# A change to a kernel

A Trainium2 kernel in Tile for eight cores. Each change is traced through the code before it is run; then its result is given, and at the end why.

## The inputs

From the reference program:

~~~python
kernel_name = 'mk_seq_preln_d1_jaxref_r4_f66671'
~~~

The reference program's inputs, by name, type and shape, before any split over the cores:

~~~text
L0_attn_x: bfloat16 [2, 2048, 256]
L0_attn_Wq: bfloat16 [256, 256]
L0_attn_bq: bfloat16 [256]
L0_attn_Wk: bfloat16 [256, 256]
L0_attn_bk: bfloat16 [256]
L0_attn_Wv: bfloat16 [256, 256]
L0_attn_bv: bfloat16 [256]
L0_attn_Wo: bfloat16 [256, 256]
L0_attn_bo: bfloat16 [256]
L0_ffn_w_gate: bfloat16 [704, 256]
L0_ffn_w_up: bfloat16 [704, 256]
L0_ffn_w_down: bfloat16 [256, 704]
~~~

## The kernel

This version passes the check below.

~~~python
import math
import numpy as np
import ml_dtypes
import concourse.bass as bass
import concourse.tile as tile
from concourse import mybir
from concourse.libnrt import get_dma_mask_from_physical, logical_to_physical_core_id
BF = mybir.dt.bfloat16
F32 = mybir.dt.float32
I32 = mybir.dt.int32
I16 = mybir.dt.int16
OP = mybir.AluOpType
AF = mybir.ActivationFunctionType
AX = mybir.AxisListType
POOL = mybir.EngineType.Pool
T = 2048
D = 256
NB = 4
GROUP8 = [list(range(8))]
def input_shard_spec():
    return {
        "L0_attn_x": ("core_a", None, None),
        "L0_attn_Wq": (("core_b", "hbm"), None),
        "L0_attn_Wk": (("core_b", "hbm"), None),
        "L0_attn_Wv": (("core_b", "hbm"), None),
        "L0_attn_bq": (("core_b", "hbm"),),
        "L0_attn_bk": (("core_b", "hbm"),),
        "L0_attn_bv": (("core_b", "hbm"),),
        "L0_ffn_w_gate": (("core_a", "core_b", "hbm"), None),
        "L0_ffn_w_up": (("core_a", "core_b", "hbm"), None),
        "L0_ffn_w_down": (("core_a", "core_b", "hbm"), None),
    }
def _consts():
    bf = ml_dtypes.bfloat16
    ident = np.eye(128, dtype=np.float32)
    perm = np.zeros((128, 128), np.float32)
    fold = np.zeros((128, 128), np.float32)
    for h in range(4):
        for r in range(16):
            perm[h * 16 + r, 32 * h + r] = 1.0
            if r < 8:
                perm[h * 16 + r + 8, 32 * h + 16 + r] = -1.0
            else:
                perm[h * 16 + r - 8, 32 * h + 16 + r] = 1.0
            fold[32 * h + r, 32 * h + r] = 1.0
            fold[32 * h + 16 + r, 32 * h + r] = 1.0
    hb = np.zeros((128, 4), np.float32)
    for i in range(64):
        hb[i, i // 16] = 1.0 / 16
    e0 = np.zeros((128, 128), np.float32)
    e0[0] = 1.0
    kk, qq = np.meshgrid(np.arange(128), np.arange(128), indexing="ij")
    neg = np.where(kk > qq, -1e6, 0.0)
    zer = np.zeros((128, 128), np.float32)
    cb = np.concatenate([ident, perm, fold, e0, neg, zer, hb], axis=1).astype(bf)
    pos = np.arange(1, T + 1, dtype=np.float64)
    theta = 2500.0 ** (-2.0 * np.arange(8) / 16)
    rope = np.zeros((128, T), np.float64)
    for h in range(4):
        for r in range(16):
            rope[32 * h + r] = np.cos(pos * theta[r % 8])
            rope[32 * h + 16 + r] = np.sin(pos * theta[r % 8])
    g = -4 * 0.55 * np.sqrt(2 * np.log(pos)) / 3
    cf = np.zeros((128, 20), np.float32)
    cf[:, :16] = g.reshape(16, 128).T
    cf[16::32, 16] = 1.0
    cf[:, 17] = -0.5
    for h in range(4):
        cf[32 * h : 32 * h + 32, 18 + h % 2] = 1.0
    return cb, rope.astype(bf), cf
class _Counted:
    def __init__(self, eng, kind):
        self._eng, self._kind, self.ns = eng, kind, 0.0
    def take(self):
        ns, self.ns = self.ns, 0.0
        return ns
    def __getattr__(self, name):
        fn = getattr(self._eng, name)
        def call(*args, **kw):
            o = kw.get("out", args[0] if args else None)
            src = kw.get("in_", kw.get("in0", kw.get("rhs", o)))
            n = src.free_size() if self._kind == "pe" else max(o.free_size(), src.free_size())
            if self._kind == "pe":
                self.ns += 0.52 * (128 if name == "transpose" else n) + 5
            else:
                psum = src.space == bass.MemoryType.PSUM
                rate = 1.05
                if name == "tensor_copy" and src.dtype == BF:
                    rate = 0.52
                elif name in ("tensor_scalar", "scalar_tensor_tensor") and psum:
                    rate = 1.16
                elif name in ("tensor_scalar", "tensor_single_scalar") and src.dtype != F32:
                    rate = 0.4
                elif name == "tensor_tensor" and src.dtype == BF and kw["in1"].dtype == BF:
                    rate = 0.52 if kw["in1"].ndim == 3 and kw["in1"].shape[1] != n // 16 else 0.8
                self.ns += 68 + rate * n
            return fn(*args, **kw)
        return call
DV = -1
class _Thread:
    def __init__(self, gen, ready=0.0):
        self.gen, self.ready, self.dve_only = gen, ready, False
def kernel(tc, ins, outs):
    nc = tc.nc
    V = _Counted(nc.vector, "dve")
    PE = _Counted(nc.tensor, "pe")
    out = outs[0]
    x = ins["L0_attn_x"]
    cb_np, rope_np, cf_np = _consts()
    cb_d = nc.inline_tensor(cb_np, name="cb")
    rope_d = nc.inline_tensor(rope_np, name="rope")
    cf_d = nc.inline_tensor(cf_np, name="cf")
    pid = nc.sync.partition_id()
    tok0 = (pid & 3) * 128
    with (
        tc.sbuf_pool(name="const", bufs=1) as cp,
        tc.sbuf_pool(name="work", bufs=2) as wp,
        tc.sbuf_pool(name="pp", bufs=6) as pp,
        tc.psum_pool(name="psS", bufs=2) as psS,
        tc.psum_pool(name="psO", bufs=1) as psO,
        tc.psum_pool(name="psM", bufs=3) as psM,
    ):
        cb = cp.tile([128, 772], BF, name="cb_s")
        rope = cp.tile([128, T], BF, name="rope_s")
        cf = cp.tile([128, 20], F32, name="cf_s")
        xt = [cp.tile([128, 4, D], BF, name=f"xt{j}") for j in range(NB)]
        xres = cp.tile([128, NB, D], BF, name="xres")
        wnat = cp.tile([64, 3, D], BF, name="wnat")
        brow = cp.tile([128, 128], BF, name="brow")
        bcol = cp.tile([64, 2], BF, name="bcol")
        bo_r = cp.tile([128, D], BF, name="bo_r")
        xrb = cp.tile([128, NB, D], F32, name="xrb")
        wo_n = cp.tile([128, 2, 256], BF, name="wo_n")
        wt = cp.tile([128, 688], BF, name="wt")
        ct = cp.tile([128, 16, 128], BF, name="ct")
        vx = [cp.tile([128, 4, 4, 32], BF, name=f"vx{j}") for j in range(NB)]
        qT = [[cp.tile([128, 512], BF, name=f"qT{j}{w}") for w in range(2)] for j in range(NB)]
        kT = [cp.tile([128, 512], BF, name=f"kT{j}") for j in range(NB)]
        yall = [cp.tile([128, D], BF, name=f"yall{j}") for j in range(NB)]
        oall = [cp.tile([128, 8, D], BF, name=f"oall{j}") for j in range(NB)]
        wall = cp.tile([128, 8, 608], BF, name="wall")
        piece = cp.tile([128, 608], BF, name="piece")
        ident = cb[:, 0:128]
        perm = cb[0:64, 128:256]
        fold = cb[:, 256:384]
        e0 = cb[:, 384:512]
        neg = cb[:, 512:640]
        zer = cb[:, 640:768]
        hb = cb[0:64, 768:772]
        nhalf = cf[:, 17:18]
        def xblk(j):
            return x[0, j * 512 : (j + 1) * 512, :].rearrange("(t p) f -> p t f", p=128)
        nc.vector.memset(brow[:], 0.0)
        nc.sync.dma_start(out=xt[0][:], in_=xblk(0))
        nc.scalar.dma_start(out=cb[:], in_=cb_d[:])
        for i, n in enumerate(("q", "k", "v")):
            nc.scalar.dma_start(out=wnat[:, i, :], in_=ins[f"L0_attn_W{n}"][:, :])
        nc.sync.dma_start(out=cf[:], in_=cf_d[:])
        for i, n in enumerate(("q", "k")):
            nc.sync.dma_start(
                out=bcol[:, i : i + 1], in_=ins[f"L0_attn_b{n}"][:].rearrange("(p o) -> p o", o=1)
            )
        nc.sync.dma_start(out=brow[0:1, 0:64], in_=ins["L0_attn_bv"][:].rearrange("(o p) -> o p", o=1))
        nc.sync.dma_start(out=brow[0:1, 64:128], in_=ins["L0_attn_bq"][:].rearrange("(o p) -> o p", o=1))
        nc.sync.dma_start(out=rope[:, 0:512], in_=rope_d[:, 0:512])
        nc.sync.dma_start(out=xt[1][:], in_=xblk(1))
        nc.sync.dma_start(out=rope[:, 512:T], in_=rope_d[:, 512:T])
        nc.sync.dma_start(out=xt[2][:], in_=xblk(2))
        nc.sync.dma_start(out=xt[3][:], in_=xblk(3))
        nc.gpsimd.memset(wt[64:128, 0:512], 0.0)
        nc.sync.dma_start(out=wt[0:88, 0:256], in_=ins["L0_ffn_w_gate"][:, :])
        nc.sync.dma_start(out=wt[0:88, 256:512], in_=ins["L0_ffn_w_up"][:, :])
        nc.sync.dma_start(
            out=wt[:, 512:688], in_=ins["L0_ffn_w_down"][:, :].rearrange("r (c k) -> (r c) k", c=4)
        )
        nc.sync.dma_start(
            out=wo_n[:], in_=ins["L0_attn_Wo"][:, :].rearrange("(a p) f -> p a f", p=128)
        )
        nc.sync.dma_start(
            out=bo_r[:], in_=ins["L0_attn_bo"][:].rearrange("(o p) -> o p", o=1).to_broadcast([128, D])
        )
        for j in range(NB):
            nc.sync.dma_start(out=xres[:, j, :], in_=x[0, bass.ds(tok0 + j * 512, 128), :])
        nc.gpsimd.memset(ct[:, 0:4, :], 0.0)
        for j in range(NB):
            nc.gpsimd.memset(vx[j][:], 1.0)
        nc.gpsimd.memset(ct[:, 4:16, :], 0.0)
        with tc.collective(
            replica_groups=GROUP8,
            shared_outs=[wall[:], *[t[:] for t in yall], *[t[:] for t in oall]],
            sems=1 + 2 * NB,
        ) as cc:
            wsem, ysem, osem = cc.sems[0], cc.sems[1 : 1 + NB], cc.sems[1 + NB :]
            obank = {}
            olist = {}
            pend = []
            def stats(src, n, tag):
                st = wp.tile([128, n, 6], F32, name=f"st{tag}")
                mv = wp.tile([128, n, 2], F32, name=f"mv{tag}")
                for t in range(n):
                    V.bn_stats(out=st[:, t, :], in_=src[:, t, :])
                for t in range(n):
                    V.bn_aggr(out=mv[:, t, :], in_=st[:, t, :])
                return mv
            def rstd(mv, n, tag):
                ve = wp.tile([128, n], F32, name=f"ve{tag}")
                nc.gpsimd.tensor_scalar(
                    out=ve[:], in0=mv[:, :, 1], scalar1=1e-5, scalar2=1.0, op0=OP.add, op1=OP.mult
                )
                rs = wp.tile([128, n], F32, name=f"rs{tag}")
                nc.gpsimd.tensor_tensor(out=rs[:], in0=ve[:], in1=nhalf.to_broadcast([128, n]), op=OP.pow)
                return rs
            def normed(src, mv, rs, n, xh):
                for t in range(n):
                    V.tensor_scalar(
                        out=xh[:, t, :], in0=src[:, t, :], scalar1=mv[:, t, 0:1], scalar2=rs[:, t : t + 1],
                        op0=OP.subtract, op1=OP.mult,
                    )
            wqk = cp.tile([128, 2, 2, 128], BF, name="wqk")
            wvq = cp.tile([128, 2, 128], BF, name="wvq")
            bext = cp.tile([128, 8], F32, name="bext")
            gk = cp.tile([128, 16, 4], F32, name="gk")
            def proj_weights():
                p1 = psM.tile([128, 2, 2, 128], F32, name="m")
                for i in range(2):
                    for kt in range(2):
                        PE.matmul(
                            p1[:, i, kt, :], lhsT=wnat[:, i, kt * 128 : kt * 128 + 128], rhs=perm,
                            start=True, stop=True,
                        )
                nc.scalar.copy(out=wqk[:], in_=p1[:])
                p2 = psM.tile([128, 2, 2, 64], F32, name="m")
                for kt in range(2):
                    for w, i in ((0, 2), (1, 0)):
                        PE.matmul(
                            p2[:, kt, w, :], lhsT=wnat[:, i, kt * 128 : kt * 128 + 128],
                            rhs=ident[0:64, 0:64], start=True, stop=True,
                        )
                nc.scalar.copy(out=wvq[:].rearrange("p k (w o) -> p k w o", w=2), in_=p2[:])
                kl1 = wp.tile([64, 1], F32, name="kl1")
                V.tensor_reduce(
                    out=kl1[:], in_=wnat[:, 1, :], axis=AX.X, op=OP.add, apply_absolute_value=True
                )
                kab = wp.tile([64, 1], F32, name="kab")
                V.tensor_reduce(
                    out=kab[:], in_=bcol[:, 1:2], axis=AX.X, op=OP.max, apply_absolute_value=True
                )
                kv = wp.tile([64, 1], BF, name="kv")
                V.scalar_tensor_tensor(
                    out=kv[:], in0=kl1[:], scalar=1.2533 / 16, in1=kab[:], op0=OP.mult, op1=OP.add
                )
                p3 = psM.tile([128, 8], F32, name="m")
                for i in range(2):
                    PE.matmul(
                        p3[:, i : i + 1], lhsT=perm, rhs=bcol[:, i : i + 1], start=True, stop=True
                    )
                PE.matmul(
                    p3[:, 4:8], lhsT=kv[:, 0:1].to_broadcast([64, 128]), rhs=hb, start=True, stop=True
                )
                V.tensor_copy(out=bext[:, 0:2], in_=p3[:, 0:2])
                V.tensor_copy(out=bext[:, 4:8], in_=p3[:, 4:8])
                V.tensor_tensor(
                    out=gk[:],
                    in0=cf[:, 0:16].unsqueeze(2).to_broadcast([128, 16, 4]),
                    in1=bext[:, 4:8].unsqueeze(1).to_broadcast([128, 16, 4]),
                    op=OP.mult,
                )
            def project(j, act):
                mv = stats(xt[j], 4, "a")
                rs = rstd(mv, 4, "a")
                yield 1450
                xh = wp.tile([128, 4, D], BF, name="xh")
                normed(xt[j], mv, rs, 4, xh)
                yield
                xT = [wp.tile([128, 512], BF, name=f"xT{kt}") for kt in range(2)]
                if act:
                    both = psS.tile([128, 2, 1024], BF, name="s")
                    pt = [both[:, 0, 0:512], both[:, 1, 0:512]]
                else:
                    both = psM.tile([128, 2, 512], BF, name="m")
                    pt = [both[:, 0, :], both[:, 1, :]]
                for t in range(4):
                    for kt in range(2):
                        PE.transpose(
                            pt[kt][:, t * 128 : t * 128 + 128], xh[:, t, kt * 128 : kt * 128 + 128], ident
                        )
                if act:
                    nc.scalar.copy(out=xT[0][:], in_=pt[0])
                else:
                    V.tensor_copy(out=xT[0][:], in_=pt[0])
                V.tensor_copy(out=xT[1][:], in_=pt[1])
                yield
                def token_major(c0):
                    pv = psM.tile([128, 4, 64], F32, name="m")
                    for t in range(4):
                        for kt in range(2):
                            PE.matmul(
                                pv[:, t, :], lhsT=xT[kt][:, t * 128 : t * 128 + 128],
                                rhs=wvq[:, kt, c0 : c0 + 64], start=(kt == 0), stop=False,
                            )
                        PE.matmul(pv[:, t, :], lhsT=e0, rhs=brow[:, c0 : c0 + 64], start=False, stop=True)
                    return pv[:].rearrange("p t (h d) -> p t h d", h=4)
                pq = token_major(64)
                qm = wp.tile([128, 4, 4], F32, name="qm")
                V.tensor_reduce(out=qm[:], in_=pq, axis=AX.X, op=OP.max, apply_absolute_value=True)
                V.tensor_tensor(
                    out=ct[:, 4 * j : 4 * j + 4, 16::32], in0=qm[:], in1=gk[:, 4 * j : 4 * j + 4, :], op=OP.mult
                )
                if not act:
                    yield
                trs = {}
                for i in (1, 0):
                    pq = psM.tile([128, 512], F32, name="m")
                    for kt in range(2):
                        PE.matmul(pq[:], lhsT=wqk[:, i, kt, :], rhs=xT[kt][:], start=(kt == 0), stop=(kt == 1))
                    trs[i] = wp.tile([128, 512], BF, name=f"tr{i}")
                    V.scalar_tensor_tensor(
                        out=trs[i][:], in0=pq[:], scalar=bext[:, i : i + 1],
                        in1=rope[:, j * 512 : j * 512 + 512], op0=OP.add, op1=OP.mult,
                    )
                    if i == 1 or not act:
                        yield
                pf = psM.tile([128, 512], F32, name="m")
                PE.matmul(pf[:], lhsT=fold, rhs=trs[1][:], start=True, stop=True)
                if act:
                    nc.scalar.activation(out=kT[j][:], in_=pf[:], func=AF.Identity, bias=cf[:, 16:17])
                else:
                    V.tensor_scalar(out=kT[j][:], in0=pf[:], scalar1=cf[:, 16:17], scalar2=None, op0=OP.add)
                yield
                pf = psM.tile([128, 512], F32, name="m")
                PE.matmul(pf[:], lhsT=fold, rhs=trs[0][:], start=True, stop=False)
                for t in range(4):
                    PE.matmul(
                        pf[:, t * 128 : t * 128 + 128], lhsT=ct[:, 4 * j + t, :], rhs=ident,
                        start=False, stop=(t == 3),
                    )
                if act:
                    nc.scalar.activation(out=qT[j][0][:], in_=pf[:], func=AF.Copy, scale=cf[:, 18:19])
                for w in range(1 if act else 0, 2):
                    V.tensor_scalar(
                        out=qT[j][w][:], in0=pf[:], scalar1=cf[:, 18 + w : 19 + w], scalar2=None, op0=OP.mult
                    )
                yield
                pv = token_major(0)
                if act:
                    nc.scalar.copy(out=vx[j][:, :, :, 0:16], in_=pv)
                else:
                    V.tensor_copy(out=vx[j][:, :, :, 0:16], in_=pv)
                yield
            def scores(j, kt, p):
                q0 = max(0, (kt - 4 * j) * 128)
                s = psS.tile([128, 2, 512], F32, name="s")
                for hh in range(2):
                    r = 64 * hh
                    PE.matmul(
                        s[:, hh, q0:512],
                        lhsT=kT[kt // 4][r : r + 64, (kt % 4) * 128 : (kt % 4) * 128 + 128],
                        rhs=qT[j][p][r : r + 64, q0:512], start=True, stop=(kt < 4 * j), tile_position=(r, 0),
                        skip_group_check=True,
                    )
                if kt >= 4 * j:
                    for hh in range(2):
                        PE.matmul(
                            s[:, hh, q0 : q0 + 128], lhsT=ident, rhs=neg, start=False, stop=True,
                            skip_group_check=True,
                        )
                pr = pp.tile([128, 2, 512], BF, name="p")
                def exp():
                    nc.scalar.activation(out=pr[:, :, q0:512], in_=s[:, :, q0:512], func=AF.Exp, scale=0.25)
                return pr, exp
            def av():
                j, kt, prs = pend.pop(0)
                q0 = max(0, (kt - 4 * j) * 128)
                last = kt == 4 * j + 3
                if kt == 0:
                    obank[j] = psO.tile([128, 512], F32, name="o")
                o = obank[j]
                for h in range(4):
                    PE.matmul(
                        o[32 * h : 32 * h + 32, q0:512], lhsT=vx[kt // 4][:, kt % 4, h, :],
                        rhs=prs[h % 2][0][:, h // 2, q0:512], start=(kt == 0), stop=last,
                        tile_position=(0, 32 * h), skip_group_check=True,
                    )
                if not last:
                    PE.matmul(
                        o[0:32, 256:512], lhsT=zer[:, 0:32], rhs=cb[:, 0:256], start=False, stop=False,
                        tile_position=(0, 0), skip_group_check=True,
                    )
                if last:
                    urgent.append(_Thread(ynorm(j), clk["pe"] + 500))
            def ynorm(j):
                o = obank[j]
                oT = wp.tile([128, 512], BF, name="oT")
                if j == NB - 1:
                    nc.scalar.copy(out=oT[:, 0:256], in_=o[:, 0:256])
                    V.tensor_copy(out=oT[:, 256:512], in_=o[:, 256:512])
                else:
                    V.tensor_copy(out=oT[:], in_=o[:])
                yield
                po = psM.tile([128, 4, 128], BF, name="m")
                for qt in range(4):
                    PE.transpose(po[:, qt, :], oT[:, qt * 128 : qt * 128 + 128], ident)
                of = po[:].rearrange("p a (h d) -> p (a h) d", d=32)
                rl = wp.tile([128, 16], F32, name="rl")
                V.reciprocal(out=rl[:], in_=of[:, :, 16])
                y = wp.tile([128, 4, 64], BF, name="y")
                V.tensor_tensor(
                    out=y[:].rearrange("p a (h d) -> p (a h) d", d=16), in0=of[:, :, 0:16],
                    in1=rl[:].unsqueeze(2).to_broadcast([128, 16, 16]), op=OP.mult,
                )
                send_y(j, y)
                ysent.add(j)
                yield
            def targets(arm, ranks):
                res = []
                for r in ranks:
                    phys = logical_to_physical_core_id(arm.logical - arm.logical % 8 + r, arm.node_id_4)
                    res.append((phys % 8, get_dma_mask_from_physical(int(arm) % 128, phys)))
                return res
            def send_y(j, y):
                for arm in tc.SwitchCoreId([POOL], n=128):
                    me = arm.logical % 8
                    b, g = me // 4, me % 4
                    tr = []
                    for s, (pnc, _) in enumerate(targets(arm, [4 * b + s for s in range(4)])):
                        tr.append(
                            bass.RemoteDMATransfer(
                                dma_engine_mask=0xF << (4 * ((s - g) % 4)),
                                src=y[:, s, :],
                                dst=bass.Dst(
                                    yall[j][:, g * 64 : g * 64 + 64], rid=arm.pa.rid, pnc=pnc, write_sem=ysem[j].sem
                                ),
                            )
                        )
                    cc.remote_dma_fused(tr)
                cc.wait_inc(ysem[j], 16, acquire=[yall[j][:]])
            def send_o(j):
                ot = olist[j]
                for arm in tc.SwitchCoreId([POOL, mybir.EngineType.SP], n=128):
                    me = arm.logical % 8
                    ((pnc, mask),) = targets(arm, [0])
                    cc.remote_dma(
                        oall[j][:, me, :], ot[:], remote_sem=osem[j], pid=pnc, routing_id=arm.pa.rid,
                        dma_engine_mask=mask,
                    )
                    if me == 0:
                        total = 0
                        for r in range(8):
                            pr = logical_to_physical_core_id(arm.logical + r, arm.node_id_4)
                            total += bin(get_dma_mask_from_physical(pr, int(arm) % 128)).count("1")
                        cc.wait_inc(osem[j], total, acquire=[oall[j][:]])
                        for b in range(2):
                            nc.sync.dma_start(
                                out=out[b, j * 512 : j * 512 + 512, :].rearrange("(g p) f -> p g f", g=4),
                                in_=oall[j][:, 4 * b : 4 * b + 4, :],
                            )
            def quant_exact(src, nb, dst):
                v = src.rearrange("p (n e) -> p n e", e=16)
                am = wp.tile([128, nb], F32, name="wam")
                V.tensor_reduce(out=am[:], in_=v, axis=AX.X, op=OP.max, apply_absolute_value=True)
                sc = wp.tile([128, nb], F32, name="wsc")
                V.tensor_scalar(
                    out=sc[:], in0=am[:], scalar1=1.0 / 6, scalar2=1e-12, op0=OP.mult, op1=OP.max
                )
                inv = wp.tile([128, nb], F32, name="winv")
                V.reciprocal(out=inv[:], in_=sc[:])
                V.tensor_scalar(
                    out=inv[:], in0=inv[:], scalar1=1.0 - 2.0**-22, scalar2=None, op0=OP.mult
                )
                xn = wp.tile([128, nb, 16], F32, name="wxn")
                yield DV
                V.tensor_tensor(
                    out=xn[:], in0=v, in1=inv[:].unsqueeze(2).to_broadcast([128, nb, 16]), op=OP.mult
                )
                ex = wp.tile([128, nb, 16], F32, name="wex")
                V.tensor_single_scalar(
                    out=ex[:].bitcast(I32), in_=xn[:].bitcast(I32), scalar=0x7F800000, op=OP.bitwise_and
                )
                yield DV
                V.tensor_scalar(
                    out=ex[:], in0=ex[:], scalar1=1.0, scalar2=1.5 * 2.0**22, op0=OP.max, op1=OP.mult
                )
                V.tensor_tensor(out=xn[:], in0=xn[:], in1=ex[:], op=OP.add)
                yield DV
                V.tensor_tensor(out=xn[:], in0=xn[:], in1=ex[:], op=OP.subtract)
                V.tensor_tensor(
                    out=dst.rearrange("p (n e) -> p n e", e=16), in0=xn[:],
                    in1=sc[:].unsqueeze(2).to_broadcast([128, nb, 16]), op=OP.mult,
                )
            def quant(src, nb, dst, tag):
                v = src.rearrange("p (n e) -> p n e", e=16)
                am = wp.tile([128, nb], F32, name=f"am{tag}")
                V.tensor_reduce(out=am[:], in_=v, axis=AX.X, op=OP.max, apply_absolute_value=True)
                yield DV
                sc = wp.tile([128, nb], BF, name=f"sc{tag}")
                V.tensor_scalar(
                    out=sc[:], in0=am[:], scalar1=1.0 / 6, scalar2=1e-12, op0=OP.mult, op1=OP.max
                )
                inv = wp.tile([128, nb], BF, name=f"inv{tag}")
                yield DV
                with nc.allow_low_precision(reason="the block scale multiplies bf16 data"):
                    V.reciprocal(out=inv[:], in_=sc[:])
                yield DV
                xn = wp.tile([128, nb, 16], BF, name=f"xn{tag}")
                V.tensor_tensor(
                    out=xn[:], in0=v, in1=inv[:].unsqueeze(2).to_broadcast([128, nb, 16]), op=OP.mult
                )
                yield DV
                ex = wp.tile([128, nb, 16], BF, name=f"ex{tag}")
                V.tensor_single_scalar(
                    out=ex[:].bitcast(I16), in_=xn[:].bitcast(I16), scalar=0x7F80, op=OP.bitwise_and
                )
                yield DV
                V.tensor_scalar(
                    out=ex[:], in0=ex[:], scalar1=1.0, scalar2=96.0, op0=OP.max, op1=OP.mult
                )
                yield DV
                V.tensor_tensor(out=xn[:], in0=xn[:], in1=ex[:], op=OP.add)
                yield DV
                V.tensor_tensor(out=xn[:], in0=xn[:], in1=ex[:], op=OP.subtract)
                yield DV
                V.tensor_tensor(
                    out=dst.rearrange("p (n e) -> p n e", e=16), in0=xn[:],
                    in1=sc[:].unsqueeze(2).to_broadcast([128, nb, 16]), op=OP.mult,
                )
            def ffn_weights():
                wq = cp.tile([128, 688], BF, name="wq")
                yield from quant_exact(wt[:], 43, wq[:])
                yield
                pt = psM.tile([128, 4, 128], BF, name="m")
                for i in range(4):
                    PE.transpose(pt[:, i, 0:88], wq[0:88, i * 128 : i * 128 + 128], ident[0:88, 0:88])
                V.tensor_copy(
                    out=piece[:, 0:352].rearrange("p (i o) -> p i o", i=4), in_=pt[:, :, 0:88]
                )
                yield
                pd = psM.tile([128, 2, 128], BF, name="m")
                for hf in range(2):
                    PE.transpose(pd[0:88, hf, :], wq[:, 512 + hf * 88 : 600 + hf * 88], ident)
                nc.gpsimd.memset(piece[64:128, 352:608], 0.0)
                for hf in range(2):
                    V.tensor_copy(
                        out=piece[0:88, 352 + hf * 128 : 480 + hf * 128].rearrange("p (c r) -> p c r", c=4),
                        in_=pd[0:88, hf, :].rearrange("p (r c) -> p c r", c=4),
                    )
                inc = cc.remote_dma_broadcast_einops(
                    wall[:], piece[:], remote_sem=wsem, repeat="R p f -> S p R f"
                )
                cc.wait_inc(wsem, inc, acquire=[wall[:]])
                yield
            woT = cp.tile([128, 2, D], BF, name="woT")
            def wo_prep():
                po = psM.tile([128, 2, 2, 128], BF, name="m")
                for kt in range(2):
                    for a in range(2):
                        PE.transpose(po[:, kt, a, :], wo_n[:, a, kt * 128 : kt * 128 + 128], ident)
                V.tensor_copy(out=woT[:].rearrange("p k (a o) -> p k a o", a=2), in_=po[:])
                nc.gpsimd.tensor_tensor(
                    out=xrb[:], in0=xres[:], in1=bo_r[:].unsqueeze(1).to_broadcast([128, NB, D]), op=OP.add
                )
                yield
            def evac2(dst, src, both):
                if both:
                    nc.scalar.copy(out=dst[:, 0, :], in_=src[:, 0, :])
                    V.tensor_copy(out=dst[:, 1, :], in_=src[:, 1, :])
                else:
                    V.tensor_copy(out=dst[:], in_=src[:])
            def ffn(j):
                act = j == NB - 1
                while j not in ysent or len(live) > 1:
                    yield 300
                live.add(j)
                yield 2500 if not act else 0
                py = psM.tile([128, 2, 128], BF, name="m")
                for kt in range(2):
                    PE.transpose(py[:, kt, :], yall[j][:, kt * 128 : kt * 128 + 128], ident)
                yT = wp.tile([128, 2, 128], BF, name="yT")
                evac2(yT, py, act)
                yield
                po = psM.tile([128, D], F32, name="m")
                for kt in range(2):
                    PE.matmul(po[:], lhsT=yT[:, kt, :], rhs=woT[:, kt, :], start=(kt == 0), stop=(kt == 1))
                x1 = wp.tile([128, 1, D], F32, name="x1")
                V.tensor_tensor(out=x1[:, 0, :], in0=po[:], in1=xrb[:, j, :], op=OP.add)
                x2 = wp.tile([128, 1, D], BF, name="x2")
                mv = stats(x1, 1, "b")
                rs = rstd(mv, 1, "b")
                yield 1000
                normed(x1, mv, rs, 1, x2)
                x2q = wp.tile([128, D], BF, name="x2q")
                yield from quant(x2[:, 0, :], 16, x2q[:], "x")
                yield
                pt = psM.tile([128, 2, 128], BF, name="m")
                for kt in range(2):
                    PE.transpose(pt[:, kt, :], x2q[:, kt * 128 : kt * 128 + 128], ident)
                x2T = wp.tile([128, 2, 128], BF, name="x2T")
                evac2(x2T, pt, act)
                yield
                h = wp.tile([128, 704], BF, name="h")
                while "gu" in held:
                    yield 300
                held.add("gu")
                for hf in range(2):
                    gu = []
                    for w in range(2):
                        pg = psM.tile([128, 4, 88], F32, name="m")
                        for kt in range(2):
                            o0 = w * 176 + kt * 88
                            PE.matmul(
                                pg[:], lhsT=x2T[:, kt, :], rhs=wall[:, 4 * hf : 4 * hf + 4, o0 : o0 + 88],
                                start=(kt == 0), stop=(kt == 1),
                            )
                        gu.append(pg[:].rearrange("p r i -> p (r i)"))
                    if not act:
                        yield
                    th = wp.tile([128, 352], F32, name="th")
                    nc.scalar.activation(out=th[:], in_=gu[0], func=AF.Tanh, scale=0.5)
                    if not act:
                        yield 500
                    u1 = wp.tile([128, 352], F32, name="u1")
                    V.scalar_tensor_tensor(
                        out=u1[:], in0=th[:], scalar=1.0, in1=gu[1], op0=OP.add, op1=OP.mult
                    )
                    V.scalar_tensor_tensor(
                        out=h[:, hf * 352 : hf * 352 + 352], in0=u1[:], scalar=0.5, in1=gu[0],
                        op0=OP.mult, op1=OP.mult,
                    )
                    if not act:
                        yield
                held.discard("gu")
                hq = wp.tile([128, 704], BF, name="hq")
                yield from quant(h[:], 44, hq[:], "h")
                yield
                ph = psM.tile([128, 8, 128], BF, name="m")
                for r in range(8):
                    PE.transpose(ph[0:88, r, :], hq[:, r * 88 : r * 88 + 88], ident)
                hT = wp.tile([88, 8, 128], BF, name="hT")
                if act:
                    nc.scalar.copy(out=hT[:, 0:3, :], in_=ph[0:88, 0:3, :])
                    V.tensor_copy(out=hT[:, 3:8, :], in_=ph[0:88, 3:8, :])
                else:
                    V.tensor_copy(out=hT[:], in_=ph[0:88, :, :])
                yield
                pd = psM.tile([128, 8, 32], F32, name="m")
                for t in range(8):
                    c, hf = t // 2, t % 2
                    o0 = 352 + hf * 128 + c * 32
                    PE.matmul(
                        pd[:], lhsT=hT[:, t, :], rhs=wall[0:88, :, o0 : o0 + 32], start=(t == 0), stop=(t == 7)
                    )
                ot = wp.tile([128, D], BF, name=f"ot{j}")
                V.tensor_tensor(
                    out=ot[:], in0=x1[:, 0, :], in1=pd[:].rearrange("p r o -> p (r o)"), op=OP.add
                )
                olist[j] = ot
                send_o(j)
                live.discard(j)
                yield
            ysent, live = set(), set()
            late = [None]
            clk = {"act": 0.0, "act0": 0.0, "pe": 0.0, "dve": 0.0, "mode": ""}
            held = set()
            urgent = []
            queue = []
            def step(only=None):
                for lst in (urgent, queue):
                    for th in lst:
                        if only is not None:
                            if th not in only:
                                continue
                        elif clk["dve"] > clk["pe"] + 900:
                            continue
                        elif th.ready > (max(clk["dve"], clk["pe"]) if th.dve_only else clk["pe"]):
                            continue
                        V.take(), PE.take()
                        try:
                            extra = next(th.gen) or 0
                            th.dve_only = extra == DV
                            extra = max(extra, 0)
                        except StopIteration:
                            lst.remove(th)
                            return True
                        pe, dve = PE.take(), V.take()
                        if pe:
                            clk["pe"] = max(clk["pe"], th.ready) + pe + (0 if clk["mode"] == "full" else 109)
                            clk["mode"] = "full"
                        if dve:
                            clk["dve"] = max(clk["dve"], th.ready, clk["pe"] + 250 if pe else 0) + dve
                        th.ready = max(th.ready, clk["dve"], clk["pe"] + 250 if pe else 0) + 130 + extra
                        return True
                return False
            def drain(threads):
                live_ = lambda: [t for t in threads if t in urgent or t in queue]
                while live_():
                    first = min(live_(), key=lambda t: t.ready)
                    if first.ready > (max(clk["dve"], clk["pe"]) if first.dve_only else clk["pe"]) + 100:
                        now = clk["pe"]
                        if step():
                            continue
                        ready = [t.ready for t in urgent + queue if t.ready > now] + [clk["dve"] - 700]
                        clk["pe"] = max(now + 50, min(first.ready, *[r for r in ready if r > now] or [first.ready]))
                        continue
                    step([first])
            def start(gen):
                th = _Thread(gen, clk["pe"])
                queue.append(th)
                return th
            def attention(j):
                for kt in range(4 * j + 4):
                    prs = []
                    for p in range(2):
                        PE.take()
                        prs.append(scores(j, kt, p))
                        prev, late[0] = late[0], prs[-1]
                        q0 = max(0, (kt - 4 * j) * 128)
                        clk["pe"] = max(clk["pe"], clk["act0"] + 100) + (0 if clk["mode"] == "row" else 109)
                        clk["pe"] += 0.52 * (512 - q0) + (220 if kt >= 4 * j else 0)
                        clk["mode"] = "full" if kt >= 4 * j else "row"
                        clk["act0"] = clk["act"]
                        clk["act"] = max(clk["act"], clk["pe"] + 250) + 51 + 0.833 * 2 * (512 - q0)
                        if p == 1:
                            if pend:
                                av()
                                clk["pe"] += 500
                                clk["mode"] = "col"
                            pend.append((j, kt, prs))
                        while clk["pe"] < clk["act0"] + 150 and step():
                            pass
                        if prev is not None:
                            prev[1]()
            with tc.manual_schedule():
                warm = wp.tile([128, 1], F32, name="warm")
                V.memset(warm[:], 0.0)
                nc.scalar.activation(out=warm[:], in_=warm[:], func=AF.Exp)
                p0 = start(project(0, True))
                step([p0])
                p1 = start(project(1, True))
                step([p1])
                proj_weights()
                w = [start(ffn_weights()), start(wo_prep())]
                drain([p0])
                attention(0)
                drain([p1])
                p2 = start(project(2, False))
                queue.insert(0, queue.pop())
                attention(1)
                drain([p2])
                p3 = start(project(3, False))
                queue.insert(0, queue.pop())
                f = [start(ffn(j)) for j in range(3)]
                attention(2)
                drain([p3])
                attention(3)
                late[0][1]()
                av()
                drain(urgent[:])
                drain(f)
                drain([start(ffn(3))])
~~~

## The check

Each version is built for the chip and then run in the instruction-level simulator with its race detector on. The run must end, and the outputs must be finite and agree with the reference within bounds. A version can fail by a data race, a semaphore race, a deadlock, NaN or inf, wrong values, a read of memory that it has not written, or a refusal by the build. The simulator fills memory that was never written with NaN and refuses most reads of bytes that still belong to an earlier tile. Tile gives a tile its slot at its first write; tiles of one tag take their slots in the order in which the code first writes them, while other ready work may be reordered; a deadlock over slots is found when the kernel is built.

## Change 1, to the kernel above

~~~diff
--- before.py
+++ after.py
@@ -67,7 +67,8 @@
     cf[:, 17] = -0.5
     for h in range(4):
         cf[32 * h : 32 * h + 32, 18 + h % 2] = 1.0
-    return cb, rope.astype(bf), cf
+    first = np.concatenate([cb, cf.view(np.uint16).view(bf), rope[:, 0:512].astype(bf)], axis=1)
+    return first, rope[:, 512:].astype(bf)
 class _Counted:
     def __init__(self, eng, kind):
         self._eng, self._kind, self.ns = eng, kind, 0.0
@@ -106,10 +107,9 @@
     PE = _Counted(nc.tensor, "pe")
     out = outs[0]
     x = ins["L0_attn_x"]
-    cb_np, rope_np, cf_np = _consts()
+    cb_np, rope_np = _consts()
     cb_d = nc.inline_tensor(cb_np, name="cb")
     rope_d = nc.inline_tensor(rope_np, name="rope")
-    cf_d = nc.inline_tensor(cf_np, name="cf")
     pid = nc.sync.partition_id()
     tok0 = (pid & 3) * 128
     with (
@@ -120,9 +120,8 @@
         tc.psum_pool(name="psO", bufs=1) as psO,
         tc.psum_pool(name="psM", bufs=3) as psM,
     ):
-        cb = cp.tile([128, 772], BF, name="cb_s")
-        rope = cp.tile([128, T], BF, name="rope_s")
-        cf = cp.tile([128, 20], F32, name="cf_s")
+        cb = cp.tile([128, 772 + 40 + 512], BF, name="cb_s")
+        rope_t = cp.tile([128, T - 512], BF, name="rope_s")
         xt = [cp.tile([128, 4, D], BF, name=f"xt{j}") for j in range(NB)]
         xres = cp.tile([128, NB, D], BF, name="xres")
         wnat = cp.tile([64, 3, D], BF, name="wnat")
@@ -147,44 +146,47 @@
         neg = cb[:, 512:640]
         zer = cb[:, 640:768]
         hb = cb[0:64, 768:772]
+        cf = cb[:, 772:812].bitcast(F32)
         nhalf = cf[:, 17:18]
+        def rope(j):
+            return cb[:, 812:1324] if j == 0 else rope_t[:, j * 512 - 512 : j * 512]
         def xblk(j):
             return x[0, j * 512 : (j + 1) * 512, :].rearrange("(t p) f -> p t f", p=128)
+        warm = wp.tile([128, 1], F32, name="warm")
+        nc.vector.memset(warm[:], 0.0)
         nc.vector.memset(brow[:], 0.0)
+        nc.scalar.activation(out=warm[:], in_=warm[:], func=AF.Exp)
         nc.sync.dma_start(out=xt[0][:], in_=xblk(0))
-        nc.scalar.dma_start(out=cb[:], in_=cb_d[:])
-        for i, n in enumerate(("q", "k", "v")):
-            nc.scalar.dma_start(out=wnat[:, i, :], in_=ins[f"L0_attn_W{n}"][:, :])
-        nc.sync.dma_start(out=cf[:], in_=cf_d[:])
+        nc.sync.dma_start(out=cb[:], in_=cb_d[:])
         for i, n in enumerate(("q", "k")):
-            nc.sync.dma_start(
+            nc.gpsimd.dma_start(
                 out=bcol[:, i : i + 1], in_=ins[f"L0_attn_b{n}"][:].rearrange("(p o) -> p o", o=1)
             )
-        nc.sync.dma_start(out=brow[0:1, 0:64], in_=ins["L0_attn_bv"][:].rearrange("(o p) -> o p", o=1))
-        nc.sync.dma_start(out=brow[0:1, 64:128], in_=ins["L0_attn_bq"][:].rearrange("(o p) -> o p", o=1))
-        nc.sync.dma_start(out=rope[:, 0:512], in_=rope_d[:, 0:512])
+        for i, n in ((1, "k"), (0, "q"), (2, "v")):
+            nc.sync.dma_start(out=wnat[:, i, :], in_=ins[f"L0_attn_W{n}"][:, :])
         nc.sync.dma_start(out=xt[1][:], in_=xblk(1))
-        nc.sync.dma_start(out=rope[:, 512:T], in_=rope_d[:, 512:T])
-        nc.sync.dma_start(out=xt[2][:], in_=xblk(2))
-        nc.sync.dma_start(out=xt[3][:], in_=xblk(3))
-        nc.gpsimd.memset(wt[64:128, 0:512], 0.0)
+        nc.gpsimd.dma_start(out=brow[0:1, 0:64], in_=ins["L0_attn_bv"][:].rearrange("(o p) -> o p", o=1))
+        nc.gpsimd.dma_start(out=brow[0:1, 64:128], in_=ins["L0_attn_bq"][:].rearrange("(o p) -> o p", o=1))
+        nc.sync.dma_start(out=rope_t[:], in_=rope_d[:])
+        nc.vector.memset(ct[:, 0:4, :], 0.0)
+        for j in range(NB):
+            (nc.gpsimd if j else nc.vector).memset(vx[j][:], 1.0)
+        nc.vector.memset(wt[64:128, 0:512], 0.0)
         nc.sync.dma_start(out=wt[0:88, 0:256], in_=ins["L0_ffn_w_gate"][:, :])
         nc.sync.dma_start(out=wt[0:88, 256:512], in_=ins["L0_ffn_w_up"][:, :])
         nc.sync.dma_start(
             out=wt[:, 512:688], in_=ins["L0_ffn_w_down"][:, :].rearrange("r (c k) -> (r c) k", c=4)
         )
+        nc.sync.dma_start(out=xt[2][:], in_=xblk(2))
         nc.sync.dma_start(
             out=wo_n[:], in_=ins["L0_attn_Wo"][:, :].rearrange("(a p) f -> p a f", p=128)
         )
+        nc.sync.dma_start(out=xt[3][:], in_=xblk(3))
         nc.sync.dma_start(
             out=bo_r[:], in_=ins["L0_attn_bo"][:].rearrange("(o p) -> o p", o=1).to_broadcast([128, D])
         )
         for j in range(NB):
             nc.sync.dma_start(out=xres[:, j, :], in_=x[0, bass.ds(tok0 + j * 512, 128), :])
-        nc.gpsimd.memset(ct[:, 0:4, :], 0.0)
-        for j in range(NB):
-            nc.gpsimd.memset(vx[j][:], 1.0)
-        nc.gpsimd.memset(ct[:, 4:16, :], 0.0)
         with tc.collective(
             replica_groups=GROUP8,
             shared_outs=[wall[:], *[t[:] for t in yall], *[t[:] for t in oall]],
@@ -268,10 +270,23 @@
             def project(j, act):
                 mv = stats(xt[j], 4, "a")
                 rs = rstd(mv, 4, "a")
-                yield 1450
                 xh = wp.tile([128, 4, D], BF, name="xh")
-                normed(xt[j], mv, rs, 4, xh)
-                yield
+                if act:
+                    yield 1450
+                    normed(xt[j], mv, rs, 4, xh)
+                    yield
+                else:
+                    mr = wp.tile([128, 4], F32, name="mr")
+                    nc.gpsimd.tensor_tensor(out=mr[:], in0=mv[:, :, 0], in1=rs[:], op=OP.mult)
+                    nc.gpsimd.tensor_scalar(
+                        out=mr[:], in0=mr[:], scalar1=-1.0, scalar2=0.0, op0=OP.mult, op1=OP.add
+                    )
+                    for t in range(4):
+                        nc.gpsimd.tensor_scalar(
+                            out=xh[:, t, :], in0=xt[j][:, t, :], scalar1=rs[:, t : t + 1],
+                            scalar2=mr[:, t : t + 1], op0=OP.mult, op1=OP.add,
+                        )
+                    yield 3500
                 xT = [wp.tile([128, 512], BF, name=f"xT{kt}") for kt in range(2)]
                 if act:
                     both = psS.tile([128, 2, 1024], BF, name="s")
@@ -316,7 +331,7 @@
                     trs[i] = wp.tile([128, 512], BF, name=f"tr{i}")
                     V.scalar_tensor_tensor(
                         out=trs[i][:], in0=pq[:], scalar=bext[:, i : i + 1],
-                        in1=rope[:, j * 512 : j * 512 + 512], op0=OP.add, op1=OP.mult,
+                        in1=rope(j), op0=OP.add, op1=OP.mult,
                     )
                     if i == 1 or not act:
                         yield
@@ -468,10 +483,10 @@
                     out=inv[:], in0=inv[:], scalar1=1.0 - 2.0**-22, scalar2=None, op0=OP.mult
                 )
                 xn = wp.tile([128, nb, 16], F32, name="wxn")
-                yield DV
-                V.tensor_tensor(
+                nc.gpsimd.tensor_tensor(
                     out=xn[:], in0=v, in1=inv[:].unsqueeze(2).to_broadcast([128, nb, 16]), op=OP.mult
                 )
+                yield 1600
                 ex = wp.tile([128, nb, 16], F32, name="wex")
                 V.tensor_single_scalar(
                     out=ex[:].bitcast(I32), in_=xn[:].bitcast(I32), scalar=0x7F800000, op=OP.bitwise_and
@@ -480,13 +495,16 @@
                 V.tensor_scalar(
                     out=ex[:], in0=ex[:], scalar1=1.0, scalar2=1.5 * 2.0**22, op0=OP.max, op1=OP.mult
                 )
-                V.tensor_tensor(out=xn[:], in0=xn[:], in1=ex[:], op=OP.add)
-                yield DV
-                V.tensor_tensor(out=xn[:], in0=xn[:], in1=ex[:], op=OP.subtract)
-                V.tensor_tensor(
+                yield
+                nc.gpsimd.tensor_tensor(out=xn[:], in0=xn[:], in1=ex[:], op=OP.add)
+                yield 1600
+                nc.gpsimd.tensor_tensor(out=xn[:], in0=xn[:], in1=ex[:], op=OP.subtract)
+                yield 1600
+                nc.gpsimd.tensor_tensor(
                     out=dst.rearrange("p (n e) -> p n e", e=16), in0=xn[:],
                     in1=sc[:].unsqueeze(2).to_broadcast([128, nb, 16]), op=OP.mult,
                 )
+                yield 1600
             def quant(src, nb, dst, tag):
                 v = src.rearrange("p (n e) -> p n e", e=16)
                 am = wp.tile([128, nb], F32, name=f"am{tag}")
@@ -729,18 +747,24 @@
                         if prev is not None:
                             prev[1]()
             with tc.manual_schedule():
-                warm = wp.tile([128, 1], F32, name="warm")
-                V.memset(warm[:], 0.0)
-                nc.scalar.activation(out=warm[:], in_=warm[:], func=AF.Exp)
-                p0 = start(project(0, True))
+                p0, p1 = start(project(0, True)), start(project(1, True))
                 step([p0])
-                p1 = start(project(1, True))
+                proj_weights()
                 step([p1])
-                proj_weights()
+                step([p0])
+                step([p0])
+                step([p1])
+                step([p0])
+                step([p0])
+                nc.vector.memset(ct[:, 4:16, :], 0.0)
+                step([p1])
+                step([p0])
+                step([p0])
+                clk.update(act=600.0, act0=0.0, pe=0.0, dve=600.0)
+                p0.ready, p1.ready = 0.0, 500.0
                 w = [start(ffn_weights()), start(wo_prep())]
-                drain([p0])
                 attention(0)
-                drain([p1])
+                drain([p0, p1])
                 p2 = start(project(2, False))
                 queue.insert(0, queue.pop())
                 attention(1)
~~~

### Trace

1. Hunks in order.
 - `_consts` packs `cb` (772 columns), `cf` viewed as 40 bf16 columns and the first 512 rope columns into one array. The other rope array has 1536 columns.
 - `cf_d` goes. Tile `cb` becomes [128, 1324], `rope_t` is [128, 1536], and tile `cf` goes.
 - `cf` becomes a bitcast view and `rope(j)` a function. The `warm` block moves up. Loads change queue and order, and memsets move from Pool to Vector.
 - `project`: the non-act branch normalises on Pool with a new tag `mr`.
 - `in1=rope(j)`.
 - `quant_exact`: four tensor_tensor instructions go to Pool.
 - Driver: an explicit run of `step` calls, the `ct[:, 4:16, :]` memset among them, a `clk.update`, and `drain([p0, p1])`.

2. Packing. `cf` is C-contiguous float32 [128, 20], so `.view(np.uint16)` gives [128, 40] and `.view(bf)` keeps the bits. 772+40+512 = 1324 equals the tile's width, so `out=cb[:], in_=cb_d[:]` matches, with the same dtype on both sides. The cast that the Trainium skill's DMA page reserves for GpSimd is therefore not needed on the Sync queue. The view starts at byte 772*2 = 1544 = 4*386, and a row is 2648 = 4*662 bytes, so fp32 alignment holds (the Trainium skill's SBUF page asks for a multiple of the element size).

3. Does the bit view put NaN where something computes on it? Low halves of the `g` floats may look like bf16 NaNs, since about 1 pattern in 256 has an all-ones exponent. The bf16 readers of `cb` are `ident` through `hb` (columns 0 to 772), `cb[:, 0:256]` in `av`, and columns 812 to 1324 for rope. None touches 772 to 812 as bf16. Only the DMA moves those columns under that dtype, and it copies bytes. Whether a tool inspects DMA payloads is not shown, so a small doubt remains.

4. Uses of `cf` and `rope`. `cf[:, 0:16].unsqueeze(2)`, `cf[:, 16:17]`, `cf[:, 18 + w : 19 + w]` and `nhalf.to_broadcast` index an access pattern of 20 columns, as before. `rope(0)` is `cb[:, 812:1324]`. `rope(1)` is `rope_t[:, 0:512]`, holding original columns 512 to 1024. `rope(3)` is 1024:1536, the last third. Every old `rope[:, ...]` use is replaced.

5. Loads and memsets. `brow` is memset on Vector in full, then rows `[0:1]` are loaded from the gpsimd queue; Tile orders the overlap. `wt[64:128, 0:512]` is memset before the gate and up loads over partitions 0 to 88, as the text order requires. The down load fills columns 512 to 688 on all 128 partitions. `vx[0]` to `vx[3]` are all still memset, one on Vector and three on Pool. All four `xt` blocks, `wnat` 0 to 2 and both `bcol` columns are loaded. Each remaining reader has its writer.

6. Is the late `nc.vector.memset(ct[:, 4:16, :], 0.0)` able to erase the query factors of project(1)? Counting the act generator:
 - Y1 is stats.
 - Y2 is normed.
 - Y3 is the transposes.
 - Y4 is `qm`, the `ct` write and `trs[1]`.
 - Y5 is `trs[0]` and `kT`.
 - Y6 is `qT`.
 - Y7 is `vx`.

 Calls on p1 are one before the p0 pair, one after it, and one after the memset, three in all; the last runs Y3. The `ct[:, 4:8, 16::32]` write is Y4, so it follows the memset. p0's Y4 writes `ct[:, 0:4, ...]`, zeroed in the prologue. p2 and p3 write later still. The erase does not occur.

7. Is project(0) complete when `attention(0)` starts without `drain([p0])`? Calls on p0 are 1 + 2 + 2 + 2 = 7, so Y7 has been emitted: `kT[0]`, both `qT[0]` tiles and `vx[0]` are written in program order first. The thread stays in the queue, and its next `next` raises StopIteration, which removes it. `drain([p0, p1])` tolerates either state, because `live_` filters on membership.

8. `proj_weights` now comes after p0's Y1. Outside `proj_weights`, its products `wqk`, `wvq`, `bext` and `gk` are first read in Y4, later in the calls. `ident` for Y3 comes from `cb` by DMA. No reader precedes its writer.

9. Slots. Tag `m` (3 banks): p1, p2 and p3 are each copied out inside `proj_weights`, and Y4 to Y7 each evacuate what they fill within their own step. Tag `s` (2 slots): p0's `both` and p1's `both` are each read out in Y3 before the first `scores`. Work tags `xh`, `xT0`, `tr1`, `mva`, `rsa` have 2 slots, used by p0 and p1 together. p2 starts only after `drain([p0, p1])`, so slots have their last readers already emitted. `mr` is used by p2 and p3 only. No slot cycle closes.

10. Pool normalisation. `mr` = mean*rs, then *-1 + 0, then `xt*rs + mr` = (x - mean)*rs. Operands are SBUF tiles, so the PSUM ban on GpSimd is untouched. The scalars are [128, 1] fp32 columns. Pool to Pool dependencies stay on the same partitions and Tile also orders them. Rounding differs only below the bf16 output. The merged yield changes the resume count, but p2 and p3 are drained, not counted.

11. `quant_exact` on Pool. `v` and `inv` are SBUF, `xn` is fp32. The add and subtract of `ex` need fp32 rounding at each store: `xn` is F32 and the two are separate instructions, and the Trainium skill's GPSIMD page says the elementwise path computes in fp32. The magic constant rounds as before. The masked `ex` on Vector reads `xn` after the Pool write, ordered by Tile. The final product writes all of `wq`.

12. Can the slower `quant_exact` yields let `ffn` emit its read of `wall` before the broadcast that fills it? The four 1600 waits plus the rest of the thread come to about 10 to 11 µs of model time. It starts before `attention(0)`. By the model, `attention(0)` is near 4.7 µs and `attention(1)` near 12 µs, and the `f` threads are appended only afterwards. `ffn(0)` then waits 2500 and 1000 and takes the steps of `quant` before its gate matmul. In `queue` the weight thread stands before every `ffn`, so a ready step of it is taken first. The broadcast, with its `cc.wait_inc(wsem, ...)`, is emitted well ahead, and `wo_prep` likewise.

13. Semaphores. `wsem`, `ysem` and `osem`, and all waits on them, are untouched. New Pool work sits between sends in program order and adds no increment to them. `warm` is written by memset before its in-place activation.

14. Weighing. The riskiest new access is the `ct[:, 4:16, :]` memset beside p1's write; the three-call count on p1 closes it. Residual doubts are the packed fp32 bits moved as bf16, the size-changing bitcast, and Pool taking pointer scalars, none contradicted by a printed line. The forecast is a pass.

Verdict before the run: it passes the check (chance of passing: 84 in 100).

### Result

The version produced NaN or inf.

~~~text
concourse.bass_interp.WorkerFailure: Worker process crashed during simulation: 1 (exit code 1), 3 (exit code 1), 4 (exit code 1), 5 (exit code 1), 6 (exit code 1), 7 (exit code 1), 8 (exit code 1)
Worker 1 raised bass_rust.NonfiniteError: cb has 6 nan elements, 0.0035404078549848947%
(The other workers' errors are in this exception's `raised`, and on stderr.)
~~~

## Trying a fix

The message counts 6 NaN elements in `cb`, 0.0035404 percent; 6 over 128 * 1324 = 169472 gives that share, so it is the whole packed array, and `cb` is the name in `nc.inline_tensor(cb_np, name="cb")`; the tile is `cb_s`. The change's `cf.view(np.uint16).view(bf)` turns each fp32 constant into two bf16 elements. Low halves of the `g` values are arbitrary mantissa bits, and likely six have an all-ones exponent field. Step 3 saw such patterns but left only a small doubt about inspection. A repair can keep one packed load whose declared dtype is finite throughout. As fp32, a pair of bf16 constants takes its exponent from the finite upper element, and `cf` keeps its own values. Typing both array and tile F32 covers both ends of the DMA; rounding `g` would alter constants.

~~~diff
--- before.py
+++ after.py
@@ -69,5 +69,5 @@
         cf[32 * h : 32 * h + 32, 18 + h % 2] = 1.0
     first = np.concatenate([cb, cf.view(np.uint16).view(bf), rope[:, 0:512].astype(bf)], axis=1)
-    return first, rope[:, 512:].astype(bf)
+    return first.view(np.float32), rope[:, 512:].astype(bf)
 class _Counted:
     def __init__(self, eng, kind):
@@ -121,5 +121,6 @@
         tc.psum_pool(name="psM", bufs=3) as psM,
     ):
-        cb = cp.tile([128, 772 + 40 + 512], BF, name="cb_s")
+        cb_t = cp.tile([128, 662], F32, name="cb_s")
+        cb = cb_t[:].bitcast(BF)
         rope_t = cp.tile([128, T - 512], BF, name="rope_s")
         xt = [cp.tile([128, 4, D], BF, name=f"xt{j}") for j in range(NB)]
@@ -147,5 +148,5 @@
         zer = cb[:, 640:768]
         hb = cb[0:64, 768:772]
-        cf = cb[:, 772:812].bitcast(F32)
+        cf = cb_t[:, 386:406]
         nhalf = cf[:, 17:18]
         def rope(j):
@@ -158,5 +159,5 @@
         nc.scalar.activation(out=warm[:], in_=warm[:], func=AF.Exp)
         nc.sync.dma_start(out=xt[0][:], in_=xblk(0))
-        nc.sync.dma_start(out=cb[:], in_=cb_d[:])
+        nc.sync.dma_start(out=cb_t[:], in_=cb_d[:])
         for i, n in enumerate(("q", "k")):
             nc.gpsimd.dma_start(
~~~

Array and tile are both fp32 [128, 662], the same 2648 bytes a row, and every fp32 word is finite. `cf` starts at word 386, which is bf16 column 772, so no view moves. The new risk is the bitcast from F32 down to BF, sliced afterwards for matmul operands; the opposite direction already built. A second fault behind this early stop, in the Pool work or the order of steps, remains possible but the trace gives no sign of one. Chance of passing: 85 in 100.

The patched version passed the check.

The run confirms that an F32 declaration of the packed constants quiets the complaint, and that the bitcast down to BF builds and gives right values; the patched version was not run on a chip. The same bytes reach the same columns and the same readers, so only the check is quieted. The single load stays and nothing of the change is given up. Loading `cf` separately again, as before, was another place to mend, though not tried. Whether the array needed F32 apart from the tile was not tested alone.

## Why change 1 failed

The rule that decides the case is that a NaN in a constant array that the kernel loads, read through a view in whose dtype it is a NaN (here the array's own, as the DMA takes no bitcast), fails the check, even where no engine computes on it. It comes from the message and from the passing run, in which the same bytes are declared F32. Before the change, `cf` had its own float32 array and tile, so its low halves were never elements of their own.

On a chip there is no such check, and `cf` is read only through its F32 view, so the failing version's bytes would serve its readers as well.

The trace in hindsight. Step 3 found the place and closed it wrongly: "Only the DMA moves those columns under that dtype, and it copies bytes. Whether a tool inspects DMA payloads is not shown". It assumed that finiteness matters only where an engine computes. The check as stated lists NaN or inf among the failures without limiting it to the outputs, so a finiteness check on a constant in the dtype of the view that the DMA reads could not be ruled out.

Step 3 itself gave the rate of all-ones exponents. Multiplied by the 2048 low halves of `g`, it gives about eight, so non-finite elements in `cb` were to be expected. Step 14 repeated the error by listing the packed bits as a doubt that no printed line contradicted.

The recounts in step 7 (seven calls on p0) and step 6 (three on p1) hold, and the patched version keeps those lines. No run showed a second fault.

To carry over. When constants of different dtypes are packed into one tensor, work out what the foreign bits mean in the dtype of each view that reads them: float32 halves read as bf16 can give NaNs, while finite bf16 pairs read as float32 stay finite.
